# A change to a kernel

A Trainium2 kernel in Tile for eight cores. Each change is traced through the code before it is run; then its result is given, and at the end why.

## The inputs

From the reference program:

~~~python
kernel_name = 'mk_conv_seq_d1_conv_nchw512_r2_243efe'
_drawn_inputs = setup_float32
def setup_float32(seed: int=0):
    np.random.seed(seed)
    _w = jnp.asarray
    def _rec_inputs():
        import jax
        import jax.numpy as jnp
        _gk = jax.random.key(0)
        x = -9.26e-05 + 0.9999 * jax.random.normal(jax.random.fold_in(_gk, 1), (32, 256, 48, 48), jnp.float32)
        return x
    x = _rec_inputs()
    def _L0_conv_setup():
        import jax, jax.numpy as jnp
        import numpy as np
        G = 32
        EPS = 1e-05
        N_ITER = 10
        def isqrt_newton_schulz(A, num_iters):
            B, dim, _ = A.shape
            normA = jnp.linalg.norm(A.reshape(B, -1), axis=1)[:, None, None]
            Y = A / normA
            I = jnp.eye(dim, dtype=A.dtype)[None]
            Z = jnp.broadcast_to(I, A.shape)
            for _ in range(num_iters):
                T = 0.5 * (3.0 * I - Z @ Y)
                Y = Y @ T
                Z = T @ Z
            return Z / jnp.sqrt(normA)
        key = jax.random.key(0)
        kx, kw, kb = jax.random.split(key, 3)
        x = jax.random.normal(kx, (32, 256, 48, 48), dtype=jnp.float32)
        weight1 = jnp.eye(G, dtype=jnp.float32)[None] + 0.01 * jax.random.normal(kw, (1, G, G), dtype=jnp.float32)
        bias1 = 0.01 * jax.random.normal(kb, (1, G, 1), dtype=jnp.float32)
        return {'x': x, 'weight1': weight1, 'bias1': bias1}
    _L0_conv_all = _L0_conv_setup()
    _L0_conv_in = {k: v for k, v in _L0_conv_all.items() if k in ('weight1', 'bias1')}
    del _L0_conv_all
    return {'x': x, 'L0_conv_weight1': _L0_conv_in['weight1'], 'L0_conv_bias1': _L0_conv_in['bias1']}
def setup_float32(seed=0):
    import zlib
    import numpy as np
    out = dict(_drawn_inputs(seed))
    spreads = {}
    factors = {'L0_conv_bias1': 5.583}
    for name, (base, spread) in spreads.items():
        noise = np.random.default_rng([zlib.crc32(name.encode()), seed]).standard_normal(out[name].shape)
        drawn = base * np.exp(spread * noise) if base else spread * noise
        out[name] = jnp.asarray(drawn.astype(out[name].dtype))
    for name, factor in factors.items():
        out[name] = (out[name] * factor).astype(out[name].dtype)
    return out
def setup_inputs():
    return {k: jnp.asarray(v).astype(jnp.bfloat16) for k, v in setup_float32(0).items()}
~~~

## The kernel

This version passes the check below.

~~~python
import ml_dtypes
import numpy as np
import concourse.bass as bass
from concourse import mybir
from concourse.libnrt import PhysicalAddress
from concourse.replica_groups import get_dma_mask_from_physical
BF = mybir.dt.bfloat16
F32 = mybir.dt.float32
ALU = mybir.AluOpType
ACT = mybir.ActivationFunctionType
ENG = mybir.EngineType
G = 32
HW = 48 * 48
NT = 18
NS = 4
M = 8 * HW
EPS = 1e-5
N_ITER = 10
XS = 130
def input_shard_spec():
    return {"x": (("core_a", "core_b", "hbm"), None, None, None)}
def _tables():
    p = np.arange(128)
    same_g = (p[:, None] % G == p[None, :] % G).astype(np.float32)
    same_k = (p[:, None] // G == p[None, :] // G).astype(np.float32)
    eye32 = np.eye(128, 32, dtype=np.float32)
    parts = {
        "negi": -np.eye(128) / M,
        "sel": same_g[:, :G],
        "eye": eye32,
        "neps": -EPS * eye32,
        "one": np.ones((128, 32)),
        "nine": 9.0 * eye32,
        "neg3": -3.0 * eye32,
        "fold": same_g / M,
        "mask": same_k,
    }
    off, cols, o = {}, [], 0
    for k, v in parts.items():
        off[k] = (o, v.shape[1])
        cols.append(v.astype(np.float32))
        o += v.shape[1]
    return np.concatenate(cols, axis=1), off
def kernel(tc, ins, outs):
    nc = tc.nc
    x, w1, b1 = ins["x"], ins["L0_conv_weight1"], ins["L0_conv_bias1"]
    out = outs[0]
    tab_np, off = _tables()
    tab_d = nc.inline_tensor(tab_np, name="tab")
    id_d = nc.inline_tensor(np.eye(128).astype(ml_dtypes.bfloat16), name="ident")
    R = slice(0, 32)
    with (
        tc.sbuf_pool(name="res", bufs=1) as res,
        tc.sbuf_pool(name="wk", bufs=2) as wk,
        tc.psum_pool(name="pb", bufs=4) as pb,
        tc.psum_pool(name="pg", bufs=1) as pg,
        tc.psum_pool(name="ps", bufs=3) as ps,
    ):
        recv = res.tile([128, 28, HW], BF, name="recv")
        X = [[res.tile([128, HW], BF, name=f"x{s}_{h}") for h in range(2)] for s in range(NS)]
        tab = res.tile([128, tab_np.shape[1]], F32, name="tab_sb")
        ident = res.tile([128, 128], BF, name="ident_sb")
        w_sb = res.tile([32, 32], BF, name="w_sb")
        wt_sb = res.tile([32, 32], BF, name="wt_sb")
        u0 = res.tile([32, 32], F32, name="u0")
        u03 = res.tile([32, 32], F32, name="u03")
        b_sb = res.tile([128, 1], BF, name="b_sb")
        bias = res.tile([128, 1], F32, name="bias")
        zero = res.tile([128, 512], BF, name="zero")
        xts = [res.tile([128, 2 * NT, XS], BF, name=f"xt{i}") for i in range(2)]
        def T(name, rows=slice(0, 128)):
            o, n = off[name]
            return tab[rows, o : o + n]
        def load(s, h, lo, hi, eng):
            eng.dma_start(
                out=X[s][h][:, lo:hi], in_=x[s, h * 128 : (h + 1) * 128].rearrange("p a b -> p (a b)")[:, lo:hi]
            )
        def big():
            return pb.tile([128, 512], F32, name="big")
        def warm(n):
            wm = big()
            nc.tensor.matmul(wm[:, 0:n], lhsT=zero[:, 0:128], rhs=zero[:, 0:n], start=True, stop=True)
        def fill(f, n=512):
            for r in range(4):
                c = (r + 1) % 4
                nc.tensor.matmul(
                    f[32 * c : 32 * c + 32, 0:n],
                    lhsT=zero[32 * r : 32 * r + 32, 0:32],
                    rhs=zero[32 * r : 32 * r + 32, 0:n],
                    start=True,
                    stop=True,
                    tile_position=(32 * r, 32 * c),
                )
        def gram(s, cuts, dve):
            xt = xts[s % 2]
            g = pg.tile([128, 129], F32, name="gram")
            n = 0
            def turn(h, a, d, b):
                nc.vector.transpose(
                    xt[:, h * NT + a : h * NT + d, 0:128], X[s][h][:, a * 128 : d * 128].rearrange("p (t c) -> p t c", c=128)
                )
                for lo in range(d, b, 5):
                    hi = min(lo + 5, b)
                    tp = big()[:].bitcast(BF)
                    for t in range(lo, hi):
                        nc.tensor.transpose(tp[:, (t - lo) * 128 : (t - lo + 1) * 128], X[s][h][:, t * 128 : (t + 1) * 128], ident[:])
                    nc.scalar.copy(
                        xt[:, h * NT + lo : h * NT + hi, 0:128], tp[:, 0 : (hi - lo) * 128].rearrange("p (t c) -> p t c", c=128)
                    )
            def mul(h, a, d, b):
                nonlocal n
                for u in range(h * NT + a, h * NT + b):
                    nc.tensor.matmul(g[:], lhsT=xt[:, u, 0:128], rhs=xt[:, u, 0:129], start=(n == 0), stop=(n == 2 * NT - 1))
                    n += 1
            pieces = [(h, a, a + d, b) for (a, b), d in zip(zip(cuts, cuts[1:]), dve) for h in range(2)]
            for i, p in enumerate(pieces):
                turn(*p)
                if i > 1:
                    mul(*pieces[i - 2])
            for p in pieces[-2:]:
                mul(*p)
            return g
        def cov(s, g):
            gs = wk.tile([128, 129], F32, name="gs")
            nc.vector.tensor_copy(gs[:], g[:])
            sc = gs[:, 128:129]
            r_ps = ps.tile([1, 32], F32, name="sm")
            nc.tensor.matmul(r_ps[:], lhsT=sc, rhs=T("sel"), start=True, stop=True)
            c_ps = ps.tile([32, 32], F32, name="sm")
            for k in range(4):
                nc.tensor.matmul(c_ps[:], lhsT=T("negi")[:, 32 * k : 32 * k + 32], rhs=gs[:, 32 * k : 32 * k + 32], start=(k == 0), stop=False)
            rp = wk.tile([1, 32], F32, name="rp")
            nc.scalar.mul(rp[:], r_ps[:], 1.0 / M)
            nc.tensor.matmul(c_ps[:], lhsT=T("eye", R), rhs=T("neps", R), start=False, stop=False)
            nc.tensor.matmul(c_ps[:], lhsT=rp[:], rhs=rp[:], start=False, stop=True)
            return c_ps, sc
        def mean_sum(sc):
            m_ps = ps.tile([128, 1], F32, name="sm")
            nc.tensor.matmul(m_ps[:], lhsT=T("fold"), rhs=sc, start=True, stop=True)
            return m_ps
        def chain(s, c_ps, sc):
            A = wk.tile([32, 32], F32, name="A")
            nc.vector.tensor_scalar(A[:], c_ps[:], -1.0, None, ALU.mult)
            F = None
            if s == 0:
                F = big()
                fill(F)
            aa = ps.tile([32, 32], F32, name="sm")
            nc.tensor.matmul(aa[:], lhsT=A[:], rhs=A[:], start=True, stop=True)
            sq = wk.tile([32, 32], F32, name="sq")
            rs = wk.tile([32, 1], F32, name="rs")
            nc.scalar.activation(sq[:], A[:], ACT.Square, accum_out=rs[:])
            q_ps = ps.tile([32, 1], F32, name="sm")
            nc.tensor.matmul(q_ps[:], lhsT=T("one", R), rhs=rs[:], start=True, stop=True)
            m_ps = mean_sum(sc)
            if s == 0:
                fill(F)
                fill(F)
            A6 = wk.tile([32, 32], F32, name="A6")
            nc.vector.tensor_scalar(A6[:], A[:], 6.0, None, ALU.mult)
            rq = wk.tile([32, 1], F32, name="rq")
            nc.vector.reciprocal(rq[:], q_ps[:])
            rn = wk.tile([32, 1], F32, name="rn")
            nc.scalar.activation(rn[:], rq[:], ACT.Sqrt)
            mc = wk.tile([128, 1], F32, name="mc")
            nc.scalar.mul(mc[:], m_ps[:], -1.0)
            rq4 = wk.tile([32, 1], F32, name="rq4")
            nc.vector.tensor_scalar(rq4[:], rq[:], 0.25, None, ALU.mult)
            W = wk.tile([32, 32], F32, name="W")
            nc.vector.scalar_tensor_tensor(W[:], aa[:], rn[:], A6[:], ALU.mult, ALU.subtract)
            p2 = ps.tile([32, 32], F32, name="sm")
            nc.tensor.matmul(p2[:], lhsT=A[:], rhs=W[:], start=True, stop=True)
            A2 = wk.tile([32, 32], F32, name="A2")
            nc.vector.tensor_scalar(A2[:], A[:], rn[:], 2.25, ALU.mult, ALU.mult)
            if s == 0:
                fill(F)
            cf = wk.tile([32, 1], F32, name="cf")
            nc.scalar.activation(cf[:], rn[:], ACT.Sqrt, scale=0.25**N_ITER)
            u_ps = ps.tile([32, 32], F32, name="sm")
            nc.tensor.matmul(u_ps[:], lhsT=A[:], rhs=u0[:], start=True, stop=True)
            P = wk.tile([32, 32], F32, name="P")
            nc.vector.scalar_tensor_tensor(P[:], p2[:], rq4[:], A2[:], ALU.mult, ALU.add)
            U = wk.tile([32, 32], F32, name="U")
            nc.vector.scalar_tensor_tensor(U[:], u_ps[:], rn[:], u03[:], ALU.mult, ALU.subtract)
            cpos = 0
            if s == 0:
                fill(F)
            for k in range(1, N_ITER - 1):
                last = k == N_ITER - 2
                p1 = ps.tile([32, 32], F32, name="sm")
                nc.tensor.matmul(p1[:], lhsT=P[:], rhs=P[:], start=True, stop=True)
                p2 = ps.tile([32, 32], F32, name="sm")
                nc.tensor.matmul(p2[:], lhsT=T("nine", R), rhs=P[:], start=True, stop=False)
                if s == 0:
                    fill(F)
                W = wk.tile([32, 32], F32, name="W")
                nc.vector.scalar_tensor_tensor(W[:], P[:], -6.0, p1[:], ALU.mult, ALU.add)
                u_ps = ps.tile([32, 32], F32, name="sm")
                nc.tensor.matmul(u_ps[:], lhsT=T("neg3", R), rhs=U[:], start=True, stop=False)
                nc.tensor.matmul(u_ps[:], lhsT=P[:], rhs=U[:], start=False, stop=True)
                nc.tensor.matmul(p2[:], lhsT=P[:], rhs=W[:], start=False, stop=True)
                if s == 0:
                    fill(F)
                U = wk.tile([32, 32], F32, name="U")
                if last:
                    nc.scalar.mul(U[:], u_ps[:], cf[:])
                else:
                    nc.scalar.copy(U[:], u_ps[:])
                    if s == 0 and cpos < 2 * HW:
                        h, lo = divmod(cpos, HW)
                        v = X[0][h][:, lo : lo + HW // 3]
                        nc.scalar.activation(v, v, ACT.Identity, bias=mc[:])
                        cpos += HW // 3
                Pn = wk.tile([32, 32], F32, name="P")
                nc.vector.tensor_scalar(Pn[:], p2[:], 0.25, None, ALU.mult)
                P = Pn
            return P, U, mc
        def apply(s, P, U, mc):
            f_ps = ps.tile([128, 32], F32, name="sm")
            for k in range(4):
                nc.tensor.matmul(f_ps[32 * k : 32 * k + 32, :], lhsT=T("neg3", R), rhs=U[:], start=True, stop=False)
            for k in range(4):
                nc.tensor.matmul(f_ps[32 * k : 32 * k + 32, :], lhsT=P[:], rhs=U[:], start=False, stop=True)
            W = wk.tile([128, 4, 32], BF, name="AT")
            nc.vector.tensor_tensor(
                W[:], f_ps[:].unsqueeze(1).broadcast_to([128, 4, 32]), T("mask").rearrange("p (k g) -> p k g", k=4), ALU.mult
            )
            Wf = W[:].rearrange("p k g -> p (k g)")
            be = bias
            if s:
                mh = wk.tile([128, 2], BF, name="mh")
                nc.scalar.copy(mh[:, 0:1], mc[:])
                nc.vector.tensor_tensor(mh[:, 1:2], mc[:], mh[:, 0:1], ALU.subtract)
                b_ps = ps.tile([128, 1], F32, name="sm")
                nc.tensor.matmul(b_ps[:], lhsT=Wf, rhs=mh[:, 0:1], start=True, stop=False)
                nc.tensor.matmul(b_ps[:], lhsT=Wf, rhs=mh[:, 1:2], start=False, stop=True)
                be = wk.tile([128, 1], F32, name="be")
                nc.vector.tensor_tensor(be[:], bias[:], b_ps[:], ALU.add)
            i = 0
            for h in range(2):
                ed = [0, 256, 512, 1024, 1536, 2048, HW] if s == 0 and h == 0 else [0, 512, 1024, 1536, 2048, HW]
                for lo, hi in zip(ed, ed[1:]):
                    y = big()
                    nc.tensor.matmul(y[:, 0 : hi - lo], lhsT=Wf, rhs=X[s][h][:, lo:hi], start=True, stop=True)
                    dst = X[s][h][:, lo:hi]
                    if i % 2 == 0:
                        nc.scalar.activation(dst, y[:, 0 : hi - lo], ACT.Identity, bias=be[:])
                    else:
                        nc.vector.tensor_scalar(dst, y[:, 0 : hi - lo], be[:], None, ALU.add)
                    i += 1
        cuts0, dve0 = [0, 5, 10, 14, 18], [2, 2, 2, 2]
        with tc.manual_schedule(engines={ENG.PE, ENG.DVE, ENG.Activation, ENG.Pool}):
            nc.vector.memset(zero[:], 0.0)
            for xt in xts:
                nc.gpsimd.memset(xt[:, :, 128:130], 1.0)
            nc.scalar.dma_start(out=ident[:], in_=id_d[:])
            for i, (a, b) in enumerate(zip(cuts0, cuts0[1:])):
                for h in range(2):
                    load(0, h, a * 128, b * 128, nc.scalar if i == 1 else nc.sync)
            nc.scalar.preload_act_table(ACT.Sqrt)
            nc.sync.dma_start(out=w_sb[:], in_=w1[0])
            nc.sync.dma_start(out=tab[:], in_=tab_d[:])
            for k in range(4):
                nc.sync.dma_start(out=b_sb[32 * k : 32 * k + 32], in_=b1[0])
            for s in range(1, NS):
                for h in range(2):
                    load(s, h, 0, HW, nc.sync)
            for _ in range(5):
                warm(512)
            for s in range(NS):
                g = gram(s, cuts0, dve0) if s == 0 else gram(s, [0, 9, 18], [4, 4])
                if s == 0:
                    nc.vector.transpose(wt_sb[:], w_sb[:])
                    nc.vector.tensor_copy(u0[:], wt_sb[:])
                    nc.vector.tensor_scalar(u03[:], u0[:], 3.0, None, ALU.mult)
                    nc.vector.tensor_copy(bias[:], b_sb[:])
                c_ps, sc = cov(s, g)
                P, U, mc = chain(s, c_ps, sc)
                apply(s, P, U, mc)
        groups = [list(range(8))]
        slots = [[recv[:, c * 4 + j] for j in range(4)] for c in range(7)]
        order = [(1, 0), (1, 1), (4, 0), (2, 0), (5, 0), (3, 0), (4, 1), (6, 0), (5, 1), (7, 0), (2, 1), (3, 1), (6, 1), (7, 1)]
        with tc.collective(replica_groups=groups, shared_outs=[recv[:]], sems=42) as cc:
            rsem = [cc.sems[4 * c : 4 * c + 4] for c in range(7)]
            csem = [cc.sems[28 + 2 * c : 30 + 2 * c] for c in range(7)]
            for arm in tc.SwitchCoreId([ENG.Pool, ENG.SP], n=128):
                me = arm.logical % 8
                base = arm.logical - me
                phys = lambda r: _phys(arm, base + r)
                if me == 0:
                    with tc.manual_schedule(engines={ENG.SP, ENG.Pool}):
                        for s in range(NS):
                            for h in range(2):
                                ed = ([0, 256, 1024, HW], [0, 1024, HW])[h] if s == 0 else [0, HW]
                                for lo, hi in zip(ed, ed[1:]):
                                    nc.sync.dma_start(
                                        out=out[s, h * 128 : (h + 1) * 128].rearrange("p a b -> p (a b)")[:, lo:hi],
                                        in_=X[s][h][:, lo:hi],
                                    )
                            for r, h in order:
                                c = r - 1
                                pa_ = phys(r)
                                n_eng = bin(get_dma_mask_from_physical(pa_.phys, arm.pa.phys)).count("1")
                                j = 2 * (s % 2) + h
                                cc.wait_inc(rsem[c][j], n_eng, acquire=[slots[c][j]])
                                nc.sync.dma_start(
                                    out=out[4 * r + s, h * 128 : (h + 1) * 128].rearrange("p a b -> p (a b)"), in_=slots[c][j]
                                )
                                if s < 2 and h == 1:
                                    mask = get_dma_mask_from_physical(arm.pa.phys, pa_.phys)
                                    cc.remote_sem_update(
                                        csem[c][s], pid=pa_.pnc, routing_id=pa_.rid, dma_engine_mask=mask & -mask,
                                        release=[slots[c][j - 1], slots[c][j]],
                                    )
                else:
                    c = me - 1
                    pa_ = phys(0)
                    mask = get_dma_mask_from_physical(arm.pa.phys, pa_.phys)
                    for s in range(NS):
                        if s >= 2:
                            cc.wait_inc(csem[c][s - 2], 1, block_collective=True)
                        for h in range(2):
                            j = 2 * (s % 2) + h
                            cc.remote_dma(
                                slots[c][j], X[s][h][:], remote_sem=rsem[c][j], pid=pa_.pnc, routing_id=pa_.rid, dma_engine_mask=mask
                            )
def _phys(arm, logical):
    from concourse.libnrt import logical_to_physical_core_id
    return PhysicalAddress.from_phys(logical_to_physical_core_id(logical, arm.node_id_4), node_id=arm.node_id_4)
~~~

## The check

Each version is built for the chip and then run in the instruction-level simulator with its race detector on. The run must end, and the outputs must be finite and agree with the reference within bounds. A version can fail by a data race, a semaphore race, a deadlock, NaN or inf, wrong values, a read of memory that it has not written, or a refusal by the build. The simulator fills memory that was never written with NaN and refuses most reads of bytes that still belong to an earlier tile. Tile gives a tile its slot at its first write; tiles of one tag take their slots in the order in which the code first writes them, while other ready work may be reordered; a deadlock over slots is found when the kernel is built. The race detector takes semaphore waits and drains, with what follows from them, as order. Queue order serves between TensorE's matmuls and transposes, except in the row-tile case below; on another engine it does not order a compute instruction's write after an earlier compute instruction's read, whatever the distance. It also counts as data races, when nothing orders them, two engines on one PSUM bank and 32-partition quadrant, reads included; two matmuls from different row tiles of one tiling mode into one bank and quadrant; and two Pool instructions in which different Q7 cores both read or both write the same 16 partitions, the cores being counted from each operand's start partition. A wait on an engine's compute instruction covers its earlier compute instructions. Most reads of SBUF or PSUM bytes last written under another tensor's name are refused, padding included.

## Change 1, to the kernel above

~~~diff
--- before.py
+++ after.py
@@ -22,7 +22,6 @@
 def _tables():
     p = np.arange(128)
     same_g = (p[:, None] % G == p[None, :] % G).astype(np.float32)
-    same_k = (p[:, None] // G == p[None, :] // G).astype(np.float32)
     eye32 = np.eye(128, 32, dtype=np.float32)
     parts = {
         "negi": -np.eye(128) / M,
@@ -33,7 +32,6 @@
         "nine": 9.0 * eye32,
         "neg3": -3.0 * eye32,
         "fold": same_g / M,
-        "mask": same_k,
     }
     off, cols, o = {}, [], 0
     for k, v in parts.items():
@@ -115,6 +113,8 @@
             pieces = [(h, a, a + d, b) for (a, b), d in zip(zip(cuts, cuts[1:]), dve) for h in range(2)]
             for i, p in enumerate(pieces):
                 turn(*p)
+                if s == 0 and i == 0:
+                    warm(256)
                 if i > 1:
                     mul(*pieces[i - 2])
             for p in pieces[-2:]:
@@ -126,21 +126,26 @@
             sc = gs[:, 128:129]
             r_ps = ps.tile([1, 32], F32, name="sm")
             nc.tensor.matmul(r_ps[:], lhsT=sc, rhs=T("sel"), start=True, stop=True)
-            c_ps = ps.tile([32, 32], F32, name="sm")
+            cs = [ps.tile([32, 32], F32, name="sm") for _ in range(2)]
             for k in range(4):
-                nc.tensor.matmul(c_ps[:], lhsT=T("negi")[:, 32 * k : 32 * k + 32], rhs=gs[:, 32 * k : 32 * k + 32], start=(k == 0), stop=False)
+                for c_ps in cs:
+                    nc.tensor.matmul(
+                        c_ps[:], lhsT=T("negi")[:, 32 * k : 32 * k + 32], rhs=gs[:, 32 * k : 32 * k + 32], start=(k == 0), stop=False
+                    )
             rp = wk.tile([1, 32], F32, name="rp")
-            nc.scalar.mul(rp[:], r_ps[:], 1.0 / M)
-            nc.tensor.matmul(c_ps[:], lhsT=T("eye", R), rhs=T("neps", R), start=False, stop=False)
-            nc.tensor.matmul(c_ps[:], lhsT=rp[:], rhs=rp[:], start=False, stop=True)
-            return c_ps, sc
+            nc.vector.tensor_scalar(rp[:], r_ps[:], 1.0 / M, None, ALU.mult)
+            for c_ps in cs:
+                nc.tensor.matmul(c_ps[:], lhsT=T("eye", R), rhs=T("neps", R), start=False, stop=False)
+            for c_ps in cs:
+                nc.tensor.matmul(c_ps[:], lhsT=rp[:], rhs=rp[:], start=False, stop=True)
+            return cs, sc
         def mean_sum(sc):
             m_ps = ps.tile([128, 1], F32, name="sm")
             nc.tensor.matmul(m_ps[:], lhsT=T("fold"), rhs=sc, start=True, stop=True)
             return m_ps
-        def chain(s, c_ps, sc):
+        def chain(s, cs, sc):
             A = wk.tile([32, 32], F32, name="A")
-            nc.vector.tensor_scalar(A[:], c_ps[:], -1.0, None, ALU.mult)
+            nc.vector.tensor_scalar(A[:], cs[0][:], -1.0, None, ALU.mult)
             F = None
             if s == 0:
                 F = big()
@@ -149,7 +154,7 @@
             nc.tensor.matmul(aa[:], lhsT=A[:], rhs=A[:], start=True, stop=True)
             sq = wk.tile([32, 32], F32, name="sq")
             rs = wk.tile([32, 1], F32, name="rs")
-            nc.scalar.activation(sq[:], A[:], ACT.Square, accum_out=rs[:])
+            nc.scalar.activation(sq[:], cs[1][:], ACT.Square, accum_out=rs[:])
             q_ps = ps.tile([32, 1], F32, name="sm")
             nc.tensor.matmul(q_ps[:], lhsT=T("one", R), rhs=rs[:], start=True, stop=True)
             m_ps = mean_sum(sc)
@@ -221,19 +226,20 @@
                 nc.tensor.matmul(f_ps[32 * k : 32 * k + 32, :], lhsT=T("neg3", R), rhs=U[:], start=True, stop=False)
             for k in range(4):
                 nc.tensor.matmul(f_ps[32 * k : 32 * k + 32, :], lhsT=P[:], rhs=U[:], start=False, stop=True)
-            W = wk.tile([128, 4, 32], BF, name="AT")
-            nc.vector.tensor_tensor(
-                W[:], f_ps[:].unsqueeze(1).broadcast_to([128, 4, 32]), T("mask").rearrange("p (k g) -> p k g", k=4), ALU.mult
-            )
-            Wf = W[:].rearrange("p k g -> p (k g)")
+            W = wk.tile([128, 32], BF, name="AT")
+            nc.vector.tensor_copy(W[:], f_ps[:])
+            def mix(dst, src, start=True, stop=True):
+                for k in range(4):
+                    q = slice(32 * k, 32 * k + 32)
+                    nc.tensor.matmul(dst[q], lhsT=W[q, :], rhs=src[q], start=start, stop=stop, tile_position=(32 * k, 32 * k))
             be = bias
             if s:
                 mh = wk.tile([128, 2], BF, name="mh")
                 nc.scalar.copy(mh[:, 0:1], mc[:])
                 nc.vector.tensor_tensor(mh[:, 1:2], mc[:], mh[:, 0:1], ALU.subtract)
                 b_ps = ps.tile([128, 1], F32, name="sm")
-                nc.tensor.matmul(b_ps[:], lhsT=Wf, rhs=mh[:, 0:1], start=True, stop=False)
-                nc.tensor.matmul(b_ps[:], lhsT=Wf, rhs=mh[:, 1:2], start=False, stop=True)
+                mix(b_ps[:], mh[:, 0:1], stop=False)
+                mix(b_ps[:], mh[:, 1:2], start=False)
                 be = wk.tile([128, 1], F32, name="be")
                 nc.vector.tensor_tensor(be[:], bias[:], b_ps[:], ALU.add)
             i = 0
@@ -241,22 +247,22 @@
                 ed = [0, 256, 512, 1024, 1536, 2048, HW] if s == 0 and h == 0 else [0, 512, 1024, 1536, 2048, HW]
                 for lo, hi in zip(ed, ed[1:]):
                     y = big()
-                    nc.tensor.matmul(y[:, 0 : hi - lo], lhsT=Wf, rhs=X[s][h][:, lo:hi], start=True, stop=True)
+                    mix(y[:, 0 : hi - lo], X[s][h][:, lo:hi])
                     dst = X[s][h][:, lo:hi]
                     if i % 2 == 0:
                         nc.scalar.activation(dst, y[:, 0 : hi - lo], ACT.Identity, bias=be[:])
                     else:
                         nc.vector.tensor_scalar(dst, y[:, 0 : hi - lo], be[:], None, ALU.add)
                     i += 1
-        cuts0, dve0 = [0, 5, 10, 14, 18], [2, 2, 2, 2]
+        cuts0, dve0 = [0, 5, 10, 14, 18], [3, 3, 2, 2]
         with tc.manual_schedule(engines={ENG.PE, ENG.DVE, ENG.Activation, ENG.Pool}):
             nc.vector.memset(zero[:], 0.0)
             for xt in xts:
                 nc.gpsimd.memset(xt[:, :, 128:130], 1.0)
             nc.scalar.dma_start(out=ident[:], in_=id_d[:])
-            for i, (a, b) in enumerate(zip(cuts0, cuts0[1:])):
+            for a, b in zip(cuts0, cuts0[1:]):
                 for h in range(2):
-                    load(0, h, a * 128, b * 128, nc.scalar if i == 1 else nc.sync)
+                    load(0, h, a * 128, b * 128, nc.sync)
             nc.scalar.preload_act_table(ACT.Sqrt)
             nc.sync.dma_start(out=w_sb[:], in_=w1[0])
             nc.sync.dma_start(out=tab[:], in_=tab_d[:])
@@ -265,8 +271,9 @@
             for s in range(1, NS):
                 for h in range(2):
                     load(s, h, 0, HW, nc.sync)
-            for _ in range(5):
+            for _ in range(4):
                 warm(512)
+            warm(256)
             for s in range(NS):
                 g = gram(s, cuts0, dve0) if s == 0 else gram(s, [0, 9, 18], [4, 4])
                 if s == 0:
@@ -274,15 +281,16 @@
                     nc.vector.tensor_copy(u0[:], wt_sb[:])
                     nc.vector.tensor_scalar(u03[:], u0[:], 3.0, None, ALU.mult)
                     nc.vector.tensor_copy(bias[:], b_sb[:])
-                c_ps, sc = cov(s, g)
-                P, U, mc = chain(s, c_ps, sc)
+                cs, sc = cov(s, g)
+                P, U, mc = chain(s, cs, sc)
                 apply(s, P, U, mc)
         groups = [list(range(8))]
         slots = [[recv[:, c * 4 + j] for j in range(4)] for c in range(7)]
         order = [(1, 0), (1, 1), (4, 0), (2, 0), (5, 0), (3, 0), (4, 1), (6, 0), (5, 1), (7, 0), (2, 1), (3, 1), (6, 1), (7, 1)]
-        with tc.collective(replica_groups=groups, shared_outs=[recv[:]], sems=42) as cc:
-            rsem = [cc.sems[4 * c : 4 * c + 4] for c in range(7)]
-            csem = [cc.sems[28 + 2 * c : 30 + 2 * c] for c in range(7)]
+        with tc.collective(replica_groups=groups, shared_outs=[recv[:]], sems=28) as cc:
+            first = cc.sems[0:7]
+            rsem = [cc.sems[7 + 2 * c : 9 + 2 * c] for c in range(7)]
+            csem = cc.sems[21:28]
             for arm in tc.SwitchCoreId([ENG.Pool, ENG.SP], n=128):
                 me = arm.logical % 8
                 base = arm.logical - me
@@ -291,26 +299,29 @@
                     with tc.manual_schedule(engines={ENG.SP, ENG.Pool}):
                         for s in range(NS):
                             for h in range(2):
-                                ed = ([0, 256, 1024, HW], [0, 1024, HW])[h] if s == 0 else [0, HW]
+                                ed = ([0, 512, 1024, 1536, HW], [0, 512, 1536, HW])[h] if s == 0 else [0, HW]
                                 for lo, hi in zip(ed, ed[1:]):
                                     nc.sync.dma_start(
                                         out=out[s, h * 128 : (h + 1) * 128].rearrange("p a b -> p (a b)")[:, lo:hi],
                                         in_=X[s][h][:, lo:hi],
                                     )
-                            for r, h in order:
+                            for r, h in order if s == 0 else [(r, 1) for r in (1, 4, 5, 2, 3, 6, 7)]:
                                 c = r - 1
                                 pa_ = phys(r)
                                 n_eng = bin(get_dma_mask_from_physical(pa_.phys, arm.pa.phys)).count("1")
-                                j = 2 * (s % 2) + h
-                                cc.wait_inc(rsem[c][j], n_eng, acquire=[slots[c][j]])
-                                nc.sync.dma_start(
-                                    out=out[4 * r + s, h * 128 : (h + 1) * 128].rearrange("p a b -> p (a b)"), in_=slots[c][j]
-                                )
+                                sl = slots[c][2 * (s % 2) : 2 * (s % 2) + 2]
+                                if s == 0:
+                                    cc.wait_inc((first[c], rsem[c][0])[h], n_eng, acquire=[sl[h]])
+                                else:
+                                    cc.wait_inc(rsem[c][s % 2], 2 * n_eng, acquire=sl)
+                                for j in range(2) if s else [h]:
+                                    nc.sync.dma_start(
+                                        out=out[4 * r + s, j * 128 : (j + 1) * 128].rearrange("p a b -> p (a b)"), in_=sl[j]
+                                    )
                                 if s < 2 and h == 1:
                                     mask = get_dma_mask_from_physical(arm.pa.phys, pa_.phys)
                                     cc.remote_sem_update(
-                                        csem[c][s], pid=pa_.pnc, routing_id=pa_.rid, dma_engine_mask=mask & -mask,
-                                        release=[slots[c][j - 1], slots[c][j]],
+                                        csem[c], pid=pa_.pnc, routing_id=pa_.rid, dma_engine_mask=mask & -mask, release=sl
                                     )
                 else:
                     c = me - 1
@@ -318,11 +329,11 @@
                     mask = get_dma_mask_from_physical(arm.pa.phys, pa_.phys)
                     for s in range(NS):
                         if s >= 2:
-                            cc.wait_inc(csem[c][s - 2], 1, block_collective=True)
+                            cc.wait_inc(csem[c], 1, block_collective=True)
                         for h in range(2):
                             j = 2 * (s % 2) + h
                             cc.remote_dma(
-                                slots[c][j], X[s][h][:], remote_sem=rsem[c][j], pid=pa_.pnc, routing_id=pa_.rid, dma_engine_mask=mask
+                                slots[c][j], X[s][h][:], remote_sem=first[c] if j == s == 0 else rsem[c][s % 2], pid=pa_.pnc, routing_id=pa_.rid, dma_engine_mask=mask
                             )
 def _phys(arm, logical):
     from concourse.libnrt import logical_to_physical_core_id
~~~

### Trace

1. The diff, hunk by hunk.
- `_tables`: drops `same_k` and `"mask"`; `tab` shrinks by 128 columns.
- `gram`: adds `warm(256)` after the first `turn` of image 0 (tag "big", 4 slots).
- `cov`: two covariance tiles `cs`, tag "sm", 3 slots; `rp` moves from ScalarE to VectorE.
- `chain`: `A` reads `cs[0]`; Square reads `cs[1]`.
- `apply`: `W` becomes [128, 32]; `mix` issues four matmuls at `(32k, 32k)`.
- `dve0` becomes [3, 3, 2, 2]; image-0 loads all go to sync; warm-ups become four of 512 and one of 256.
- Collective: 28 semaphores as `first`, `rsem` (two per sender) and `csem` (one per sender); new output cuts, waits, releases and sender selection.

2. Table. Does anything still name the mask? The only reader was `T("mask")` in `apply`, which is removed. Offsets come from the `parts` loop and the tile width from `tab_np.shape[1]`, so the rest agrees.

3. Warm and pieces. `warm(256)` writes `wm[:, 0:256]` from `zero`, memset before it; the tile has no reader and frees after its matmul. Image-0 pieces are (0,3,5), (5,8,10), (10,12,14), (14,16,18) for each h. VectorE covers 0..3, PE covers 3..5, and so on; the union is 18 blocks. `n` still runs 0..35, so start and stop fall on the first and last matmul.

4. "sm" slots. `r_ps`, `cs[0]`, `cs[1]` take all three. Is there a slot deadlock? The next first write is `aa`; `r_ps` was released once `rp` was computed, and `rp` is needed before the `cs` groups end. Then `q_ps` can take the slot of `cs[0]`, released by `A`, and `m_ps` that of `cs[1]`, released by Square, on which `rs` and thus `q_ps` already depend. `p2` comes after `W` read `aa`. In the loop, p1, p2 and u_ps rotate as before: their readers `W`, `Pn` and `U` precede the next trip's needs. No cycle.

5. Interleaved groups in `cov`. Each `cs` tile owns a bank, since PSUM tiles are padded to a bank (4+1+3 = 8). The `start=(k == 0)` of one cannot clear the bits of the other. Each group gets four diagonal products, one eps term and one `rp` outer product ending with stop. Both hold -C. `A = -cs[0]`, and squaring `cs[1]` gives A squared. VectorE and ScalarE read different banks, so no collision. VectorE order is `gs`, `rp`, `A`; `rp` needs only `r_ps`, so nothing waits backwards.

6. `mix` values. `f_ps` quadrant k holds the same 32×32 factor. The old masked `W` was block diagonal with that block; `lhsT=W[q, :]` with `src[q]` into `dst[q]` gives the same product per quadrant. Operands are bf16 in SBUF, output fp32 in PSUM, N at most 512. The position matches the operand partitions, as the Trainium skill requires in its TensorE page. For `b_ps`, the first mix starts every quadrant and the second has `start=False`; clearing is per bank and quadrant, so the quadrants do not disturb each other.

7. Row tiles. Can two row tiles meet in one bank and quadrant? Within `mix`, row tile k writes only quadrant k. Successive `y` tiles in one bank keep that pairing. `fill` does not: row tile r writes quadrant (r+1)%4 of `F`, and `F` has no reader, so a later `y` in that bank is written by another row tile. Is there order beyond the queue? The last `fill(F)` in `chain` precedes the `f_ps` matmuls; `nc.vector.tensor_copy(W[:], f_ps[:])` waits on those, and a wait on an engine's compute instruction covers its earlier compute instructions; `mix` waits on `W`. That path orders every fill before every `y`, and closes the question.

8. Other tiles around `mix`. `f_ps` is written from row tile 0 into all quadrants; `b_ps` comes after `W` read it. `y` tiles are read by ScalarE or VectorE, whose release precedes the next image's transposes into those slots. The evacuation of `y` waits on the last of four matmuls, which covers the three before it.

9. Loads and stores. `ident` stays on the scalar queue; all image loads reach `X` by semaphore. New output cuts [0,512,1024,1536,2304] and [0,512,1536,2304] cover 2304 columns each.

10. `rsem` and `first`. Indices: `first` 0..6, `rsem` 7..20, `csem` 21..27, total 28. Sender: image 0 h=0 increments `first[c]`, h=1 `rsem[c][0]`; image 1 both halves `rsem[c][1]`; image 2 both `rsem[c][0]`; image 3 both `rsem[c][1]`. Core 0 waits n on `first[c]`, n on `rsem[c][0]`, 2n on `rsem[c][1]`, 2n on `rsem[c][0]`, 2n on `rsem[c][1]`. The counts match. Can image 2's increments meet image 0's wait? They follow the sender's `cc.wait_inc(csem[c], 1, ...)`, and core 0 updates `csem` only after both image-0 waits. For image 3 the second `csem` increment follows the image-1 wait. Each 2n wait needs all engines of both halves, so no partial count passes.

11. `csem` merge. Formerly each image had its own. Now core 0 adds 1 after image 0 and 1 after image 1, and the sender waits for one increment before image 2 and one before image 3. Is the second increment ordered after the first wait? No: image 1 is sent before that wait, so both increments can land early. Could the second arrive ahead of the first? Both are issued by core 0 in loop order, with the same single engine `mask & -mask`. The Trainium skill's DMA page says a semaphore increment is a strongly ordered write, landing only after every earlier write from that SDMA engine, across its queues. So the first to land is image 0's, and the first wait is met by it, the second by both. The page's warning about two DMAs sharing a semaphore concerns engines that finish independently; here one engine posts each. How the builder numbers the waits is not printed; successive one-increment waits give one, then two.

12. Memory under step 11. Image 2 overwrites slots 0 and 1. The image-0 update carries `release=sl` over both, and the image-1 update is issued later in the loop. Even with both landed, image 2's writes follow the image-0 release, and image 3 requires both. For each r, (r,0) precedes (r,1) in `order`, so both slots were acquired before the release.

13. Progress. Senders post images 0 and 1 without waiting; core 0 acknowledges each before it needs images 2 and 3. No cyclic wait.

14. Weighing. The fill-to-mix row-tile reuse is closed by the `tensor_copy` of `f_ps`. The riskiest new access is the shared `csem`, whose two increments can both be outstanding; the single engine in `mask & -mask` closes it, short of a detector that refuses any outstanding second increment. No other fault was found, so the forecast is a pass, with a semaphore race as the main alternative.

Verdict before the run: it passes the check (chance of passing: 62 in 100).

### Result

The version failed with a semaphore race.

~~~text
concourse.bass_interp.WorkerRaceCondition: Worker process crashed during simulation: 2 (exit code 1), 3 (exit code 1), 4 (exit code 1), 5 (exit code 1)
Worker 2 raised bass_rust.SemaphoreRace: core 0 (I-1641) increments semaphore 122:collective_21_88 from 1 to 2 and is ordered neither after Pool (I-10417)'s wait for it >= 1 nor after core 0 (I-1605) (incremented it to 1), which that wait counted: on hardware it may land first and be what that wait saw instead.
(The other workers' errors are in this exception's `raised`, and on stderr.)
~~~

## Trying a fix

On semaphore 122, `collective_21_88`, core 0's I-1641 raises 1 to 2. It is ordered neither after Pool I-10417's wait for at least 1 nor after I-1605, the increment to 1 which that wait counted. Index 21 is the start of `csem = cc.sems[21:28]`, which set this off. The sender posts images 0 and 1 before its first `csem` wait, so core 0 can issue both `remote_sem_update` calls before it. Both use one engine, but the detector does not take sharing an engine as order of a later write after an earlier one, contrary to step 11. Image 1's acknowledgement could therefore admit image 2 over slots still being read. Here each acknowledgement gets its own semaphore per sender; delaying image 1 would give up the double buffering. The merged `rsem` stays: its reuse follows an acknowledgement.

~~~diff
--- before.py
+++ after.py
@@ -288,8 +288,8 @@
         slots = [[recv[:, c * 4 + j] for j in range(4)] for c in range(7)]
         order = [(1, 0), (1, 1), (4, 0), (2, 0), (5, 0), (3, 0), (4, 1), (6, 0), (5, 1), (7, 0), (2, 1), (3, 1), (6, 1), (7, 1)]
-        with tc.collective(replica_groups=groups, shared_outs=[recv[:]], sems=28) as cc:
+        with tc.collective(replica_groups=groups, shared_outs=[recv[:]], sems=35) as cc:
             first = cc.sems[0:7]
             rsem = [cc.sems[7 + 2 * c : 9 + 2 * c] for c in range(7)]
-            csem = cc.sems[21:28]
+            csem = [cc.sems[21 + 2 * c : 23 + 2 * c] for c in range(7)]
             for arm in tc.SwitchCoreId([ENG.Pool, ENG.SP], n=128):
                 me = arm.logical % 8
@@ -322,5 +322,5 @@
                                     mask = get_dma_mask_from_physical(arm.pa.phys, pa_.phys)
                                     cc.remote_sem_update(
-                                        csem[c], pid=pa_.pnc, routing_id=pa_.rid, dma_engine_mask=mask & -mask, release=sl
+                                        csem[c][s], pid=pa_.pnc, routing_id=pa_.rid, dma_engine_mask=mask & -mask, release=sl
                                     )
                 else:
@@ -330,5 +330,5 @@
                     for s in range(NS):
                         if s >= 2:
-                            cc.wait_inc(csem[c], 1, block_collective=True)
+                            cc.wait_inc(csem[c][s - 2], 1, block_collective=True)
                         for h in range(2):
                             j = 2 * (s % 2) + h
~~~

Each acknowledgement semaphore now gains exactly one increment, so none is left for its wait to miscount. Image 2 follows the release of slots 0 and 1, and image 3 that of slots 2 and 3, which also orders the later `rsem` increments. Indices 21 to 34 fit 35 semaphores, below the 42 that built before. The remaining risk is a fault hidden by the early stop, in the `mix` row tiles or the output values; the trace supports both, so a pass is likely. Chance of passing: 88 in 100.

The patched version passed the check.

The pass confirms that one semaphore per acknowledgement closes the race; the patched version was not run on a chip. It cures the reported race and gives up the `csem` merge, with 35 semaphores instead of 28, while the `rsem` merge stays. "could therefore admit image 2 over slots still being read" is false: image 1's update is issued after image 0's, which waits for the stores of slots 0 and 1.

## Why change 1 failed

An increment that a wait did not count is safe when it is ordered after that wait, or after the increments that the wait counted. The detector reports a remote increment that the wait did not count and that nothing orders, whichever side of the wait it lands on. In the kernel before the change, `csem[c][s]` gave each wait its own semaphore with a single increment, so no later increment could be mistaken for the first.

Within one ring the detector does not order a write after an earlier write. The Trainium skill's DMA page describes a semaphore increment as a strongly ordered write, which speaks against a swap for the single engine in `mask & -mask`. If the two swapped anyway, image 0's update would already have been issued behind its release of slots 0 and 1, and image 3 needs both counts.

On a chip no harm follows from the printed lines, so only the checker objects (not run).

The trace in hindsight. Step 11 went wrong. It answered "No" to its own question whether the second increment is ordered after the first wait, and then closed the matter with the strongly ordered write of one SDMA engine. It assumed that the detector credits landing order on an engine; the check as printed names waits and drains, with what follows from them, as order, and queue order only between TensorE instructions.

Step 12's argument about the slots is sound, but it answers a data race and not a semaphore race. Step 14 named the exact place and the right alternative, yet ranked it second and repeated that the single engine settles the order.

To carry over. When a change merges two remote acknowledgement semaphores into one, check that each later increment is made to follow either the earlier wait or the increments that this wait counts, by order that the detector counts; one DMA engine for both increments is not order that this detector counts.
